# Reworking the hand-over from the node projection phase to the expert jobs: PSUM banks of the last projected tiles, first weight copies, and the last five tiles' norms, rows to send and base rows

A Trainium2 kernel in raw Bass, reviewed for correctness before it was run.

## The reference

~~~python
import numpy as np
import jax
import jax.numpy as jnp
def _softmax(x, axis=-1):
    return jax.nn.softmax(x, axis=axis)
def _gelu(x):
    return jax.nn.gelu(x, approximate=True)
def _silu(x):
    return jax.nn.silu(x)
def _sigmoid(x):
    return jax.nn.sigmoid(x)
def _layernorm(x, axis=-1, eps=1e-05):
    m = jnp.mean(x, axis=axis, keepdims=True)
    v = jnp.var(x, axis=axis, keepdims=True)
    return (x - m) / jnp.sqrt(v + eps)
def _scatter_add(tgt, idx, src, axis=0):
    return tgt.at[idx].add(src)
def _segment_sum(src, seg, n):
    return jax.ops.segment_sum(src, seg, n)
kernel_name = 'mk_gnn_ffn_d1_gnn_r16_15f1ed'
def setup_inputs(seed: int=0):
    np.random.seed(seed)
    _w = jnp.asarray
    def _rec_inputs():
        import jax
        import jax.numpy as jnp
        _gk = jax.random.key(seed)
        x = -0.0003713 + 1 * jax.random.normal(jax.random.fold_in(_gk, 1), (3125, 256), jnp.float32)
        src = jax.random.randint(jax.random.fold_in(_gk, 2), (50000,), 0, 3125, jnp.int32)
        dst = jnp.minimum((3125 * jax.random.uniform(jax.random.fold_in(_gk, 3), (50000,)) ** 2.0).astype(jnp.int32), 49999)
        _o = jnp.argsort(dst, stable=True)
        src = src[_o]
        dst = dst[_o]
        return (x, src, dst)
    x, src, dst = _rec_inputs()
    def _L0_gnn_setup():
        import jax, jax.numpy as jnp
        import numpy as np
        N = 3125
        E = 12500
        H = 8
        C = 256
        IN = 256
        NEG_SLOPE = 0.2
        EPS = 1e-16
        key = jax.random.key(seed)
        k1, k2, k3, k4, k5, k6 = jax.random.split(key, 6)
        glorot = lambda k, shape, fan: jax.random.normal(k, shape, jnp.float32) * np.sqrt(2.0 / fan)
        x = jax.random.normal(k1, (N, IN), jnp.float32)
        edge_index = jax.random.randint(k2, (2, E), 0, N, jnp.int32)
        W = glorot(k3, (IN, H * C), IN + H * C)
        att_src = glorot(k4, (H, C), C)
        att_dst = glorot(k5, (H, C), C)
        bias = jnp.zeros((C,), jnp.float32)
        return {'x': x, 'edge_index': edge_index, 'W': W, 'att_src': att_src, 'att_dst': att_dst, 'bias': bias}
    _L0_gnn_all = _L0_gnn_setup()
    _L0_gnn_in = {k: v for k, v in _L0_gnn_all.items() if k in ('W', 'att_src', 'att_dst', 'bias')}
    del _L0_gnn_all
    def _L0_ffn_setup():
        import jax, jax.numpy as jnp
        import numpy as np
        NUM_EXPERTS = 8
        TOP_K = 2
        B, S, D = (8, 512, 256)
        def _moe(tokens, router_w, w1, b1, w2, b2):
            N = tokens.shape[0]
            E = router_w.shape[0]
            logits = tokens.astype(jnp.float32) @ router_w.astype(jnp.float32).T
            probs = jax.nn.softmax(logits, axis=-1)
            rw, re = jax.lax.top_k(probs, TOP_K)
            if TOP_K > 1:
                rw = rw / jnp.maximum(rw.sum(-1, keepdims=True), 1e-12)
            rw = rw.astype(tokens.dtype)
            combine = jnp.zeros((N, E), tokens.dtype).at[jnp.arange(N)[:, None], re].set(rw)
            out = tokens
            for e in range(E):
                h = jax.nn.gelu(tokens @ w1[e] + b1[e], approximate=False)
                y = h @ w2[e] + b2[e]
                out = out + combine[:, e:e + 1] * y
            return out
        key = jax.random.key(seed)
        ks = jax.random.split(key, 4)
        scale = 1.0 / np.sqrt(D).astype(np.float32)
        return {'input_embeddings': jax.random.normal(ks[0], (B, S, D), jnp.float32), 'router_w': jax.random.normal(ks[1], (NUM_EXPERTS, D), jnp.float32) * scale, 'w1': jax.random.normal(ks[2], (NUM_EXPERTS, D, D), jnp.float32) * scale, 'b1': jnp.zeros((NUM_EXPERTS, D), jnp.float32), 'w2': jax.random.normal(ks[3], (NUM_EXPERTS, D, D), jnp.float32) * scale, 'b2': jnp.zeros((NUM_EXPERTS, D), jnp.float32)}
    _L0_ffn_all = _L0_ffn_setup()
    _L0_ffn_in = {k: v for k, v in _L0_ffn_all.items() if k in ('router_w', 'w1', 'b1', 'w2', 'b2')}
    del _L0_ffn_all
    return {'x': x, 'src': src, 'dst': dst, 'L0_gnn_W': _L0_gnn_in['W'], 'L0_gnn_att_src': _L0_gnn_in['att_src'], 'L0_gnn_att_dst': _L0_gnn_in['att_dst'], 'L0_gnn_bias': _L0_gnn_in['bias'], 'L0_ffn_router_w': _L0_ffn_in['router_w'], 'L0_ffn_w1': _L0_ffn_in['w1'], 'L0_ffn_b1': _L0_ffn_in['b1'], 'L0_ffn_w2': _L0_ffn_in['w2'], 'L0_ffn_b2': _L0_ffn_in['b2']}
def reference(x, src, dst, L0_gnn_W, L0_gnn_att_src, L0_gnn_att_dst, L0_gnn_bias, L0_ffn_router_w, L0_ffn_w1, L0_ffn_b1, L0_ffn_w2, L0_ffn_b2):
    import jax
    import jax.numpy as jnp
    def _L0_gnn_ref(x, edge_index, W, att_src, att_dst, bias):
        import jax, jax.numpy as jnp
        import numpy as np
        N = 3125
        E = 12500
        H = 8
        C = 256
        IN = 256
        NEG_SLOPE = 0.2
        EPS = 1e-16
        h = (x @ W).reshape(N, H, C)
        a_src = jnp.einsum('nhc,hc->nh', h, att_src)
        a_dst = jnp.einsum('nhc,hc->nh', h, att_dst)
        src, dst = (edge_index[0], edge_index[1])
        e = jax.nn.leaky_relu(a_src[src] + a_dst[dst], NEG_SLOPE)
        m = jax.ops.segment_max(e, dst, num_segments=N)
        e = jnp.exp(e - m[dst])
        denom = jax.ops.segment_sum(e, dst, num_segments=N)
        alpha = e / (denom[dst] + EPS)
        msg = h[src] * alpha[:, :, None]
        out = jax.ops.segment_sum(msg, dst, num_segments=N)
        return out.mean(axis=1) + bias
    def _L0_ffn_ref(input_embeddings, router_w, w1, b1, w2, b2):
        import jax, jax.numpy as jnp
        import numpy as np
        NUM_EXPERTS = 8
        TOP_K = 2
        B, S, D = (8, 512, 256)
        def _moe(tokens, router_w, w1, b1, w2, b2):
            N = tokens.shape[0]
            E = router_w.shape[0]
            logits = tokens.astype(jnp.float32) @ router_w.astype(jnp.float32).T
            probs = jax.nn.softmax(logits, axis=-1)
            rw, re = jax.lax.top_k(probs, TOP_K)
            if TOP_K > 1:
                rw = rw / jnp.maximum(rw.sum(-1, keepdims=True), 1e-12)
            rw = rw.astype(tokens.dtype)
            combine = jnp.zeros((N, E), tokens.dtype).at[jnp.arange(N)[:, None], re].set(rw)
            out = tokens
            for e in range(E):
                h = jax.nn.gelu(tokens @ w1[e] + b1[e], approximate=False)
                y = h @ w2[e] + b2[e]
                out = out + combine[:, e:e + 1] * y
            return out
        b, s, d = input_embeddings.shape
        tokens = input_embeddings.reshape(b * s, d)
        return _moe(tokens, router_w, w1, b1, w2, b2).reshape(b, s, d)
    edge_index = jnp.stack([src, dst])
    x = x + _L0_gnn_ref(_layernorm(x, axis=-1), edge_index, L0_gnn_W, L0_gnn_att_src, L0_gnn_att_dst, L0_gnn_bias)
    x = x + _L0_ffn_ref(_layernorm(x, axis=-1)[None], L0_ffn_router_w, L0_ffn_w1, L0_ffn_b1, L0_ffn_w2, L0_ffn_b2)[0]
    return x
_drawn_inputs = setup_inputs
def setup_inputs(seed=0):
    import zlib
    import numpy as np
    out = dict(_drawn_inputs(seed))
    spreads = {'L0_gnn_bias': (0.0, 0.1), 'L0_ffn_b1': (0.0, 0.327), 'L0_ffn_b2': (0.0, 0.1)}
    factors = {'L0_gnn_att_dst': 3.394}
    for name, (base, spread) in spreads.items():
        noise = np.random.default_rng([zlib.crc32(name.encode()), seed]).standard_normal(out[name].shape)
        drawn = base * np.exp(spread * noise) if base else spread * noise
        out[name] = jnp.asarray(drawn.astype(out[name].dtype))
    for name, factor in factors.items():
        out[name] = (out[name] * factor).astype(out[name].dtype)
    return out
~~~

## The kernel before

This version passed the check below.

Parts that the change does not touch are left out, as marked.

~~~python
from contextlib import ExitStack
import concourse.bass as bass
from concourse import mybir
F32 = mybir.dt.float32
I32 = mybir.dt.int32
U8 = mybir.dt.uint8
ALU = mybir.AluOpType
ACT = mybir.ActivationFunctionType
AX_X = mybir.AxisListType.X
PE, POOL, SP = mybir.EngineType.PE, mybir.EngineType.Pool, mybir.EngineType.SP
P = 128
BIG = 1e30
LN_EPS = 1e-5
SOFTMAX_EPS = 1e-16
NEG_SLOPE = 0.2
ACT_ROWS = 2
RSQRT_MAGIC = float(0x5F3759DF)
NEWTON_STEPS = 3
EXP_LOW = -87.0
LOG2E = 1.4426950408889634
ROUND = 12582912.0
EXP2_COEF = [1.53533621e-04, 1.33988746e-03, 9.61843736e-03, 5.55033247e-02, 2.40226479e-01, 6.93147203e-01]
CHUNKS = 16
BLK = 128
GROUP_KB = 3
GROUP_PLAN = ((3, 16),) * 7 + ((2, 16), (2, 12))
QUAD = 4
WORDS = 4
HOME = 32
UNIT = 2
SPREAD = 20
OVER = SPREAD - UNIT
SLOTS = HOME + OVER
ACC_RING = 3
SPREAD_RING = 8
TURN_BLOCKS = 4
TURNED_BANKS = (2, 4, 5, 6)
AHEAD_OF_STRETCHES = 28
SCORES_FIRST = 16
AHEAD_OF_VECTORS = 23
AHEAD_OF_TABLES = 12
FIRST_GATHERS = 40
UNROLL = 5
NORMS = ((0, 5), (5, 10), (10, 15), (15, 20), (20, 23), (23, 25))
FIRST_TILES = 15
FIRST_JOBS = 21
ACT_WEIGHTS = FIRST_JOBS
LAST_SENDS = {3: (20, 21), 4: (22,), 5: (23,), 6: (24,)}
SPANS_BEHIND = 9
BASE_STORES = ((1, 5), (5, 9), (9, 13), (13, 17), (17, 20))
TN_RING = 10
TN_NEAR = 2
RAW_RING = 3
AGG_RING = 3
EARLY = 2
XS_RING = 18
XS_FIRST = 10
FILLS_AHEAD_OF = XS_RING
Y_RING = 5
CLOSE = Y_RING - 1
def gat_moe_kernel(nc, x, src, dst, W, att_src, att_dst, gnn_bias, router_w, w1, b1, w2, b2, out):
    N, D = x.shape
    E = src.shape[0]
    H, C = att_src.shape
    NX = router_w.shape[0]
    TILES = -(-N // P)
    FULL = N // P
    LAST = N - FULL * P
    NB = -(-E // (BLK * 2 * QUAD)) * 2 * QUAD
    EP = NB * BLK
    TURN_ROWS = NB // TURN_BLOCKS
    RUN = TURN_BLOCKS * BLK
    TURN_LAST = E - (TURN_ROWS - 1) * RUN
    HOMES = P // HOME
    LAST_WHOLE = LAST // 16 * 16
    TURN_WHOLE = TURN_ROWS // 16 * 16
    NS = TILES * HOMES
    GB = CHUNKS * GROUP_KB
    ROOM = 2 * GB
    GROUPS = len(GROUP_PLAN)
    WHOLE = sum(kb == GROUP_KB for kb, _ in GROUP_PLAN)
    SHORT = GROUP_PLAN[WHOLE][0] * GROUP_PLAN[WHOLE][1]
    first_of = [sum(kb * ch for kb, ch in GROUP_PLAN[:g]) for g in range(GROUPS + 1)]
    LAST_BLOCKS = first_of[GROUPS] - first_of[GROUPS - 1]
    SLOT0 = -first_of[GROUPS - 1] % ROOM
    LOOPED = (WHOLE - 1) // 2 * 2 - 2
    GL = GROUP_KB * BLK
    PIECES = 2 * CHUNKS + 1
# ... lines 89 to 95 left out
    BANK = 512 // (UNIT * H)
    MAX_PLACE = (ACC_RING - 1) * BANK + HOME // UNIT - 1
    assert MAX_PLACE < 128 and UNIT == 2 and BANK == 32 and NS < 128
    ROW = D + H
    OVER_AT = HOME * H
    DUMMY_AT = SLOTS * H
    HOME_COLS = 2 * SLOTS * H
    node_table = nc.dram_tensor("node_table", [TILES * P, ROW], F32).ap()
    score_table = nc.dram_tensor("score_table", [SPREAD + TILES * P + 1, H], F32).ap()
    STRETCHES = TILES * P // UNIT
    stretch_table = nc.dram_tensor("stretch_table", [STRETCHES, SPREAD * H], F32).ap()
    dst_table = nc.dram_tensor("dst_table", [EP], I32).ap()
    agg_table = nc.dram_tensor("agg_table", [NS, P, HOME_COLS], F32).ap()
    CAP = TILES * P + P
    JOBS = 2 * N // P + NX
    SLOT_ROWS = NX * CAP + P
    ROUND_JOBS = (range(FIRST_JOBS), range(FIRST_JOBS, JOBS))
    assert FIRST_JOBS <= -(-(2 * (FIRST_TILES * P - P + LAST) - NX * (P - 1)) // P) and FIRST_TILES % UNROLL == 0
    assert Y_RING == len(BASE_STORES) and BASE_STORES[-1][1] == TILES - UNROLL
    SLOT = D + 4
    ROUND_TILES = (FIRST_TILES, TILES)
    NOBODY = 2 ** 16
    assert N <= NOBODY
    slot_table = nc.dram_tensor("slot_table", [SLOT_ROWS + 2 * P, SLOT], F32).ap()
    MIRROR = TILES * P - 1
    with ExitStack() as ctx:
        def sb(name, shape, dt=F32):
            return ctx.enter_context(nc.sbuf_tensor(name, shape, dt))
        def sem(name):
            return ctx.enter_context(nc.semaphore(name))
        CN = C + NX
        RING = ROOM * ROW + 2 * H * NX
# ... lines 128 to 146 left out
        AGG = 2 * H * P
        RAW = HOMES * HOME_COLS
# ... lines 149 to 178 left out
        SCAN = GL + 5
        NSCAN = 10
        QUADS = NB // QUAD
        STAGE = HOME_COLS
# ... lines 183 to 210 left out
        ARENA = o
# ... lines 212 to 342 left out
        WINDOW = max(len(js) for js in ROUND_JOBS)
# ... lines 344 to 354 left out
        banks = ctx.enter_context(nc.psum_tensor("banks", [P, 8, 512], F32))
# ... lines 356 to 361 left out
        JOIN_AT, FACTORS_AT, OLD_AT = GL, GL, GL + 64
# ... lines 363 to 381 left out
        BASES, BIAS_ROWS, HOME_ROWS, STEP_COLS, STEPS = range(1, 6)
# ... lines 383 to 405 left out
        alpha_scan, alphaT_done, alpha_ready, rescaled = (
            sem("alpha_scan"), sem("alphaT_done"), sem("alpha_ready"), sem("rescaled"))
        spread_ready, block_done = sem("spread_ready"), sem("block_done")
        far_rows_ready, far_done, extra_rel_ready, extra_hot_ready, extra_ready, extra_done = (
            sem("far_rows_ready"), sem("far_done"), sem("extra_rel_ready"), sem("extra_hot_ready"), sem("extra_ready"),
# ... lines 411 to 415 left out
        bias_added = sem("bias_added")
        proj_done, y1_ready, tn_ready, norms_ready = (
            sem("proj_done"), sem("y1_ready"), sem("tn_ready"), sem("norms_ready"))
        shift_ready, exp_ready = sem("shift_ready"), sem("exp_ready")
        base_done = sem("base_done")
# ... lines 421 to 429 left out
        xs_earlier += [3] + [1] * (len(in_nodes) - 1)
        assert len(xs_in) == len(xs_earlier) == XS_RING
        def xs_landed(j):
            return 16 * (xs_earlier[j % XS_RING] + j // XS_RING + 1)
        w1_ready, xs_turned, xsT_ready, up_done, h_ready, down_done, y_ready = (
            sem("w1_ready"), sem("xs_turned"), sem("xsT_ready"), sem("up_done"), sem("h_ready"), sem("down_done"),
            sem("y_ready"))
        y_sent = [sem(f"y_sent{j}") for j in range(Y_RING)]
        out_stored, end_stored = sem("out_stored"), sem("end_stored")
        def proj_bank(t):
            return (3, 7)[t] if t < 2 else (t - 2) % 4
        def y_landed(j):
            return 16 * (j // Y_RING + 2)
        LAST_Q = TILES // UNROLL - 1
        SHIFTS = {(q + 1) * UNROLL + (1 if q < LAST_Q - 1 else 0): q for q in range(LAST_Q)}
        PICKS = {t + 1: q for t, q in SHIFTS.items()}
        POSITIONS_AFTER = {t + 1: q for t, q in PICKS.items()}
        PLACES = {t + 1: q for t, q in POSITIONS_AFTER.items()}
        assert max(PLACES) == TILES - 2 and FIRST_TILES + UNROLL in SHIFTS and TILES - 3 not in (*SHIFTS, *PICKS, *PLACES)
        POSITIONS, COUNTS = slice(256, 256 + UNROLL * NX), slice(384, 384 + NX)
        def rows_of(t):
            return TILES - 1 - t
        def slot_of(b):
            return (b + SLOT0) % ROOM
        def kb_of(g):
            return GROUP_PLAN[g][0]
        def chunks_of(g):
            return GROUP_PLAN[g][1]
        def blocks_of(g):
            return chunks_of(g) * kb_of(g)
        def far_by(g):
            return 16 * sum(blocks_of(i) for i in range(g % 2, g + 1, 2))
        def got_of(g):
            return g % 2 if g < GROUPS - 2 else g - GROUPS + 4
        def got_by(g):
            return 16 * sum(blocks_of(i) for i in range(g + 1) if got_of(i) == got_of(g))
        FIRST_LOADS = kb_of(0) + kb_of(WHOLE)
        SCORE_PARTS = ((0, SCORES_FIRST), (SCORES_FIRST, TILES))
        def score_bank(a, t):
            return 1 if a else 7 if t >= SCORES_FIRST else 0
        block = ctx.enter_context(nc.Block())
        @block.sync
        def _(sp):
# ... lines 473 to 561 left out
            def load_raw(t):
# ... lines 563 to 570 left out
                elif t == RAW_RING - 1:
                    sp.wait_ge(block_done, NB + 1)
                sp.dma_start(raw[j].rearrange("p v k n h -> p v (k n h)"),
                             agg_table[t * HOMES:(t + 1) * HOMES, :, :].rearrange("v p n -> p v n")).then_inc(raw_in[j], 16)
            def load_nodes(i):
                t0, t1 = TILES - (i + 1) * UNROLL, min(FULL, TILES - i * UNROLL)
                sp.dma_start(x_all[:, t0:t1, :], x[t0 * P:t1 * P, :].rearrange("(t p) d -> p t d", p=P))\
                    .then_inc(in_nodes[i], 16)
            sp.wait_ge(block_done, first_of[GROUPS - 2] + 1)
            for k in range(2):
                sp.dma_start(W_sb[:, k, :, 0:C], W[k * P:(k + 1) * P, :].rearrange("p (h n) -> p h n", h=H)).then_inc(in_proj_w, 16)
            load_raw(0)
            sp.wait_ge(block_done, first_of[GROUPS - 2] + 2)
            load_raw(1)
            sp.wait_ge(block_done, first_of[GROUPS - 1] + 1)
            load_nodes(0)
            sp.wait_ge(last_rows_zeroed, 2)
            sp.dma_start(x_all[0:LAST_WHOLE, FULL, :], x[FULL * P:FULL * P + LAST_WHOLE, :]).then_inc(in_nodes[0], 16)
            sp.dma_start(x_all[LAST_WHOLE:LAST, FULL, :], x[FULL * P + LAST_WHOLE:N, :]).then_inc(in_nodes[0], 16)
            for t in range(2, TILES):
# ... lines 591 to 593 left out
                elif t - 6 < NX:
                    e = t - 6
                    sp.dma_start(w1_sb[:, e, :, :], w1[e].rearrange("(k p) n -> p k n", p=P)).then_inc(in_weights, 16)
                    sp.dma_start(w2_sb[:, e, :, :], w2[e].rearrange("(k p) n -> p k n", p=P)).then_inc(in_weights, 16)
                elif t - 6 == NX:
                    sp.dma_start(b2_bc.rearrange("p e n -> p (e n)"), b2.rearrange("e n -> (e n)").partition_broadcast(P))\
# ... lines 600 to 611 left out
            for j in range(TN_RING):
                sp.wait_ge(sent[j], 16 * 2 * ((FIRST_TILES - j + TN_RING - 1) // TN_RING))
            sp.wait_ge(agg_over, TILES - 1)
            sp.wait_ge(agg_own, TILES - 2 - EARLY)
# ... lines 616 to 643 left out
        def _(pool):
# ... lines 645 to 683 left out
            def gather(g, first, last):
                for s in range(first, last):
                    if g >= 2 and s % QUAD == 0:
                        pool.wait_ge(block_done, first_of[g] - ROOM + s + QUAD + 1)
                    b = first_of[g] + s
                    pool.indirect_dma_start(rows[:, slot_of(b), :], None, node_table,
# ... lines 690 to 785 left out
            far_groups(GROUPS - 2, GROUPS - 1)
            pool.wait_ge(block_done, first_of[GROUPS - 1] + 1)
            pool.memset(x_all[:, FULL, :], 0.0).then_inc(last_rows_zeroed, 1)
            pool.wait_ge(in_small, 16 * 3)
            for t in range(TILES):
                if t % UNROLL == 0:
                    i = t // UNROLL
                    pool.wait_ge(in_nodes[i], 16 * (3 if i == 0 else 1))
                pool.tensor_tensor(x_all[:, rows_of(t), :], x_all[:, rows_of(t), :], bias_bc[:, :], ALU.add).then_inc(bias_added, 1)
            def number(t):
                pool.wait_ge(tn_ready, t + 1)
                pool.tensor_copy(tn[t % TN_RING][:, D:D + 1].bitcast(I32), node_ids_i[:, rows_of(t):rows_of(t) + 1]).then_inc(pool_mark, 1)
# ... lines 798 to 809 left out
            def add_results(j):
                ahead = range(max(0, j - CLOSE), j)
                new = nc.values_load_multi_w_load_instructions(
                    job_wait[0:1, j, :], engines=[POOL], min_val=0, max_val=16,
                    skip_runtime_bounds_check_because="the table holds nothing but 0 and 16")[1]
                at_least = [pool.snap((new[CLOSE - (j - i)] & 16) + (y_landed(i) - 16)) for i in ahead]
                for n, i in zip(at_least, ahead):
                    pool.wait_ge(y_sent[i % Y_RING], n)
                pool.sem_inc(pool_mark, 1)
                pool.wait_ge(y_ready, j + 1)
                pool.indirect_dma_start(out, bass.IndirectOffsetOnAxis(xs[j % XS_RING][:, D:D + 1].bitcast(I32), 0),
                                        ybuf[j % Y_RING], None, bounds_check=N - 1, oob_is_err=False, compute_op=ALU.add)\
                    .then_inc(y_sent[j % Y_RING], 16)
            for q in range(TILES // UNROLL):
                tiles = range(q * UNROLL, (q + 1) * UNROLL)
                for t in tiles:
                    number(t)
                    for i in range(Y_RING):
                        if t + 1 == BASE_STORES[i][1]:
                            store_base(i)
                if q < TILES // UNROLL - 1:
                    pool.wait_ge(slots_ready, q + 1)
                    for t in tiles:
                        tag(t)
                    for t in tiles:
                        send(t)
            pool.wait_ge(jobs_ready, 1)
            pool.wait_ge(job_waits_ready, 1)
            pool.wait_ge(end_stored, 32)
            for i in range(Y_RING):
                pool.wait_ge(y_sent[i], 16)
            for j in range(FIRST_JOBS):
                if j == min(LAST_SENDS):
                    pool.wait_ge(slots_ready, TILES // UNROLL)
                    for t in range(TILES - UNROLL, TILES):
                        tag(t)
                for t in LAST_SENDS.get(j, ()):
                    send(t)
                add_results(j)
            pool.wait_ge(out_stored, 16)
            pool.wait_ge(jobs_ready, 2)
            pool.wait_ge(job_waits_ready, 2)
            for j in range(FIRST_JOBS, JOBS):
                add_results(j)
        @block.tensor
        def _(pe):
            pe.sem_inc(block_done, 1)
            pe.sem_inc(extra_done, 2)
            pe.sem_inc(far_done, 2)
# ... lines 859 to 867 left out
            def turn_x(pair):
                if pair >= len(TURNED_BANKS):
                    pe.wait_ge(xT_ready, pair - len(TURNED_BANKS) + 1)
                for t in range(2 * pair, min(TILES, 2 * pair + 2)):
                    i = t // UNROLL
                    pe.wait_ge(in_x[i], 16 * (1 if i < TILES // UNROLL - 1 else 3))
                    for k in range(2):
                        at = t % 2 * D + k * P
# ... lines 876 to 919 left out
            W_PARTS = 2 * H * C // P
# ... lines 921 to 983 left out
            def group(g, quad, slot, ring, size, nxt, steps):
# ... lines 985 to 997 left out
                with pe.If(is_far < 1):
                    for q in range(size // QUAD):
# ... lines 1000 to 1011 left out
                        for s in range(QUAD):
# ... lines 1013 to 1019 left out
                            add_block(at, rows[:, (slot + q * QUAD + s) % ROOM, :], spread[:, (ring + q) % SPREAD_RING * QUAD + s, :])\
                                .then_inc(block_done, 1)
                        softmax_step(q + 1)
                with pe.Else():
                    before_g = pe.value_load(far_before[0:1, bass.ds(g, 1)], min_val=0, max_val=NB)
                    with pe.Fori(0, size // 2) as s:
                        for e in range(2):
# ... lines 1027 to 1035 left out
                            pe.wait_ge(spread_ready, quad + (s // (QUAD // 2)) + 1)
                            add_block(at, far_rows[:, e, :], spread[:, bass.ds(in_ring, 1), :]).then_inc(block_done, 1)
                            with pe.If(more > 0):
                                with pe.Fori(0, more) as d:
# ... lines 1040 to 1061 left out
            for g in range(LOOPED, GROUPS):
                if g == GROUPS - 1:
                    pe.drain().then_inc(whole_done, 1)
                group(g, first_of[g] // QUAD, slot_of(first_of[g]), first_of[g] // QUAD % SPREAD_RING, blocks_of(g), min(g + 1, GROUPS - 1),
                      steps_of.get(g, (5, 9, 12, 12)))
            pe.wait_ge(in_proj_w, 16 * 2)
            pe.wait_ge(w_router_placed, 1)
            pe.wait_ge(consts_ready, 5)
            pe.wait_ge(in_small, 16 * 3)
            def project(t):
                pe.wait_ge(agg_over, t + 1)
                if t >= EARLY:
# ... lines 1074 to 1076 left out
                if t >= 4:
                    pe.wait_ge(y1_ready, t - 3)
                for k in range(2):
                    for h in range(H):
                        m = pe.matmul(bank[proj_bank(t)][:, 0:CN], aggt[t % AGG_RING][:, k * H + h, :], W_sb[:, k, h, :],
                                      start=(k == 0 and h == 0), stop=(k == 1 and h == H - 1))
                m.then_inc(proj_done, 1)
            def positions(q):
                pe.wait_ge(taken_ready, q + 1)
                t1 = (q + 1) * UNROLL
                if t1 in (FIRST_TILES, TILES):
                    pe.matmul(bank[7][:, COUNTS], ones_sq[:, :], taken[:, t1, :], start=True, stop=True)
                    pe.matmul(bank[6][:, 0:t1 * NX], ones_sq[:, :], taken[:, 0:t1, :].rearrange("p t e -> p (t e)"), start=True, stop=True)
# ... lines 1090 to 1093 left out
                pe.wait_ge(tiles_counted, n + 1)
                for i in range(2):
                    m = pe.matmul(bank[6][0:1, 256 + 64 * i:256 + 64 * i + len(ROUND_JOBS[n])], tile_of[:, i:i + 1],
                                  ident[:, 0:len(ROUND_JOBS[n])], start=True, stop=True)
                m.then_inc(tiles_turned, 1)
            def turn_xs(j):
                pe.wait_ge(xs_in[j % XS_RING], xs_landed(j))
                if j >= 2:
                    pe.wait_ge(xsT_ready, j - 1)
                elif j == 0:
                    pe.wait_ge(y1_ready, TILES - 2)
                for k in range(2):
                    m = pe.transpose(xsT_bank[j % 2][:, k * P:(k + 1) * P], xs[j % XS_RING][:, k * P:(k + 1) * P], ident[:, :])
                m.then_inc(xs_turned, 1)
            def up(j):
                pe.wait_ge(w1_ready, j + 1)
                if j < 2:
                    pe.wait_ge(y1_ready, TILES - 1 + j)
                pe.wait_ge(xsT_ready, j + 1)
                if j >= 2:
                    pe.wait_ge(h_ready, j - 1)
                for f in range(2):
                    for k in range(2):
                        m = pe.matmul(h_bank[j % 2][:, f * P:(f + 1) * P],
                                      w1_now[j % 2][:, k, f * P:(f + 1) * P],
                                      xsT[j % 2][:, k, :], start=(k == 0), stop=(k == 1))
                m.then_inc(up_done, 1)
            def down(j):
                if j == FIRST_JOBS:
                    pe.wait_ge(jobs_ready, 2)
                e = pe.value_load(job_expert[0:1, j:j + 1], min_val=0, max_val=NX - 1)
                pe.wait_ge(h_ready, j + 1)
                if j >= 2:
                    pe.wait_ge(y_ready, j - 1)
                for f in range(2):
                    m = pe.matmul(y_bank[j % 2][:, 0:D], h_sb[j % 2][:, f, :],
                                  w2_sb[:, bass.ds(e, 1), f, :].rearrange("p e n -> p (e n)"),
                                  start=(f == 0), stop=(f == 1))
                m.then_inc(down_done, 1)
            for t in range(TILES - 1):
                project(t)
                if t in POSITIONS_AFTER:
                    positions(POSITIONS_AFTER[t])
                if t == FIRST_TILES + UNROLL + 1:
                    turn_tiles(0)
            pe.wait_ge(jobs_ready, 1)
            turn_xs(0)
            turn_xs(1)
            project(TILES - 1)
            pe.wait_ge(in_weights, 16 * 2 * NX)
            up(0)
            up(1)
            turn_xs(2)
            down(0)
            for j in range(1, JOBS):
                if j + 1 < JOBS:
                    up(j + 1)
                if j + 2 < JOBS:
                    turn_xs(j + 2)
                down(j)
                if j == 3:
                    positions(TILES // UNROLL - 1)
                elif j == SPANS_BEHIND:
                    turn_tiles(1)
        @block.scalar
        def _(act):
# ... lines 1160 to 1197 left out
            for v in range(NS):
                j, n = v % ACC_RING, v // ACC_RING
                act.wait_ge(acc_free, v + 1)
                act.wait_ge(block_done, now[0])
                act.wait_ge(extra_done, now[1])
                act.wait_ge(rescaled, now[2])
# ... lines 1204 to 1216 left out
            def own_part(t):
                act.wait_ge(raw_in[t % RAW_RING], 16 * (t // RAW_RING + 1))
                if t >= AGG_RING:
                    act.wait_ge(proj_done, t - AGG_RING + 1)
                elif t == 2:
                    for j in range(ACC_RING):
                        act.wait_ge(stage_out[j], 16 * ((NS - j + ACC_RING - 1) // ACC_RING))
# ... lines 1224 to 1227 left out
                a.then_inc(agg_own, 1)
            def rows_to_send(t):
                act.wait_ge(norms_ready, sum(start <= t for start, _ in NORMS))
                if t >= TN_RING:
                    act.wait_ge(sent[t % TN_RING], 16 * 2 * (t // TN_RING))
                act.activation(tn[t % TN_RING][:, 0:D], x_all[:, rows_of(t), :], ACT.Identity, bias=half[:, t:t + 1],
                               scale=rstd[:, t:t + 1]).then_inc(tn_ready, 1)
            def base(t):
                act.wait_ge(tn_ready, t + 1)
                act.activation(x_all[:, rows_of(t), :], x_all[:, rows_of(t), :], ACT.Identity, bias=half[:, t:t + 1],
                               scale=inv_tmp[:, t:t + 1]).then_inc(base_done, 1)
            def exps(q):
                act.wait_ge(shift_ready, q + 1)
                act.activation(logits[:, :, :], logits[:, :, :], ACT.Exp).then_inc(exp_ready, 1)
            def copy_xsT(j):
                act.wait_ge(xs_turned, j + 1)
                if j >= 2:
                    act.wait_ge(up_done, j - 1)
                act.copy(xsT[j % 2][:, :, :], xsT_bank[j % 2][:, 0:D].rearrange("p (k n) -> p k n", k=2)).then_inc(xsT_ready, 1)
            def gelus(j):
                if j == FIRST_JOBS:
                    act.wait_ge(jobs_ready, 2)
                e = act.value_load(job_expert[0:1, j:j + 1], min_val=0, max_val=NX - 1)
                act.wait_ge(up_done, j + 1)
                if j >= 2:
                    act.wait_ge(down_done, j - 1)
                for f in range(2):
                    g = act.activation(h_sb[j % 2][:, f, :], h_bank[j % 2][:, f * P:(f + 1) * P], ACT.Gelu,
                                       bias=b1_sb[:, bass.ds(e, 1), f:f + 1].rearrange("p e n -> p (e n)"))
                g.then_inc(h_ready, 1)
                act.wait_ge(weight_ready, j + 1)
                if j >= 3:
                    act.wait_ge(y_ready, j - 2)
                act.activation(b2_now[j % 3], b2_bc[:, bass.ds(e, 1), :].rearrange("p e n -> p (e n)"), ACT.Copy,
                               scale=job_w[j % 3][:, 1:2]).then_inc(b2_ready, 1)
            def bring_w1(j):
                e = act.value_load(job_expert[0:1, j:j + 1], min_val=0, max_val=NX - 1)
                act.wait_ge(up_done, j - 1)
                act.copy(w1_now[j % 2][:, :, :], w1_sb[:, bass.ds(e, 1), :, :].rearrange("p e k n -> p (e k) n")).then_inc(w1_ready, 1)
            for t in range(TILES):
                if t in PICKS:
                    exps(PICKS[t])
                if t + 2 < TILES:
                    own_part(t + 2)
                if t and t % UNROLL == 0:
                    for n in range(t - UNROLL, t):
                        rows_to_send(n)
                    for n in range(t - UNROLL, t):
                        base(n)
            for t in range(TILES - UNROLL, TILES - 2):
                rows_to_send(t)
            for t in range(TILES - UNROLL, TILES - 2):
                base(t)
            act.wait_ge(jobs_ready, 1)
            act.wait_ge(in_b2, 16)
            copy_xsT(0)
            copy_xsT(1)
            gelus(0)
            act.wait_ge(in_weights, 16 * 2 * NX)
            bring_w1(2)
            copy_xsT(2)
            gelus(1)
            bring_w1(3)
            exps(TILES // UNROLL - 1)
            for t in range(TILES - 2, TILES):
                rows_to_send(t)
            for t in range(TILES - 2, TILES):
                base(t)
            copy_xsT(3)
            for j in range(2, JOBS):
                gelus(j)
                if j + 2 < ACT_WEIGHTS:
                    bring_w1(j + 2)
                if j + 2 < JOBS:
                    copy_xsT(j + 2)
        @block.vector
        def _(dve):
            count = [0]
            def link(ins):
                count[0] += 1
                ins.then_inc(dve_chain, 1)
# ... lines 1309 to 1318 left out
            def exp(to, x, scaled, u, n, r, q):
                link(dve.tensor_scalar(scaled, x, LOG2E, EXP_LOW * LOG2E, ALU.mult, ALU.max))
                link(dve.tensor_scalar(n, scaled, ROUND, ROUND, ALU.add, ALU.subtract))
                link(dve.tensor_tensor(r, scaled, n, ALU.subtract))
# ... lines 1323 to 1370 left out
            for t in range(TILES):
                if t % UNROLL == 0:
                    i = t // UNROLL
                    dve.wait_ge(in_x[i], 16 * (1 if i < TILES // UNROLL - 1 else 3))
                if t == UNROLL:
                    center_va(0)
# ... lines 1377 to 1545 left out
            def flags(g):
# ... lines 1547 to 1549 left out
                line = dst_scan[g % 2]
                dve.wait_ge(in_scan[g % 2], 16 * (2 if g == 0 else g // 2 + 1 + (g % 2 == 0) + (g == GROUPS - 1)))
                dve.tensor_tensor(keep[:, 0:n + 1], line[:, 0:n + 1], line[:, 1:n + 2], ALU.is_equal).then_inc(scan_read, 1)
                dve.wait_ge(scan_read, g + 1)
# ... lines 1554 to 1587 left out
            def local_softmax(g):
# ... lines 1589 to 1591 left out
                F, M, U, V, R = (b[:, 0:n] for b in (buf_F, buf_M, buf_U, buf_N, buf_R))
# ... lines 1593 to 1614 left out
            def join_pieces(g):
# ... lines 1616 to 1619 left out
                F, X, U, V, R, Q = (b[:, :] for b in (piece_f, piece_x, piece_u, piece_n, piece_r, piece_q))
                M, S = piece_m[:, :], piece_s[:, :]
# ... lines 1622 to 1635 left out
            def weigh(g):
                keep, first_mask, last_mask, hot, ends, inner = masks(g)
                n = kb_of(g) * BLK
                X, T = buf_X[:, 0:n], buf_R[:, 0:n]
# ... lines 1640 to 1654 left out
            def rescale(g, at, cols):
                if g > 0:
                    dve.wait_ge(block_done, first_of[g] + 1)
                    if g == GROUPS - 1:
                        dve.wait_ge(whole_done, 1)
# ... lines 1660 to 1667 left out
            def spreads(g):
                keep, first_mask, last_mask, hot, ends, inner = masks(g)
                for q in range(blocks_of(g) // QUAD):
                    quad = first_of[g] // QUAD + q
                    if quad >= SPREAD_RING:
                        dve.wait_ge(block_done, (quad - SPREAD_RING + 1) * QUAD + 1)
                    s = quad % SPREAD_RING * QUAD
                    dve.tensor_tensor(
# ... lines 1676 to 1699 left out
            def over_part(t):
                j = t % RAW_RING
                dve.wait_ge(raw_in[j], 16 * (t // RAW_RING + 1))
                if t == 1:
                    dve.wait_ge(block_done, NB + 1)
                if t >= AGG_RING:
                    dve.wait_ge(proj_done, t - AGG_RING + 1)
# ... lines 1707 to 1727 left out
            def add_node(t):
# ... lines 1729 to 1732 left out
                dve.scalar_tensor_tensor(x_all[:, rows_of(t), :], bank[proj_bank(t)][:, 0:D], 1.0 / H, x_all[:, rows_of(t), :], ALU.mult, ALU.add)\
                    .then_inc(y1_ready, 1)
                dve.wait_ge(y1_ready, t + 1)
                link(dve.bn_stats(stats[:, t, :], x_all[:, rows_of(t), :]))
            def normalise(t0, tiles):
                a = slice(t0, t0 + tiles)
                link(dve.tensor_tensor(mean[:, a], stats[:, a, 1], stats[:, a, 4], ALU.add))
# ... lines 1740 to 1747 left out
                dve.tensor_scalar(inv_tmp[:, a], rstd[:, a], 1.0, None, ALU.add).then_inc(norms_ready, 1)
                dve.wait_ge(norms_ready, [stop for _, stop in NORMS].index(t0 + tiles) + 1)
            def parts(q):
                tiles = slice(q * UNROLL, (q + 1) * UNROLL)
# ... lines 1752 to 1810 left out
            def count_jobs(n):
                if n == 0:
                    dve.wait_ge(pos_done, FIRST_TILES // UNROLL)
                    link(dve.tensor_tensor(counts[:, :], bank[7][:, COUNTS], slot_base[:, :], ALU.subtract))
                    link(dve.tensor_copy(counts_i[:, :], counts[:, :]))
# ... lines 1816 to 1872 left out
            def waits(n):
# ... lines 1874 to 1876 left out
                def ahead_of(i):
                    line = spans[:, i, 0:jobs]
                    return bass.AP(tensor=line.tensor, offset=line.offset, ap=[line.ap[0], [1, jobs], [1, CLOSE]])
                def wide(v):
                    return v.unsqueeze(2).to_broadcast([1, jobs, CLOSE])
                dve.wait_ge(tiles_turned, n + 1)
                turned = bank[6][0:1, 256:384].rearrange("p (i j) -> p i j", i=2)[:, :, 0:jobs]
# ... lines 1884 to 1886 left out
                A, B = meets[:, 0:jobs, :], meets_back[:, 0:jobs, :]
# ... lines 1888 to 1900 left out
            link(dve.memset(spans[:, 1, 0:CLOSE], float(TILES)))
            link(dve.memset(zero_rows[:, :], 0.0))
            dve.memset(zero_rows[:, D:D + 1].bitcast(I32), NOBODY).then_inc(fills_ready, 1)
            expert_of = {}
            def read_expert(j):
                expert_of[j] = (dve.value_load(job_expert[0:1, j:j + 1], min_val=0, max_val=NX - 1))
            def bring_w1(j):
                if j == ACT_WEIGHTS:
                    dve.wait_ge(w1_ready, j)
                if j >= 2:
                    dve.wait_ge(up_done, j - 1)
                dve.tensor_scalar(w1_now[j % 2][:, :, :],
                                  w1_sb[:, bass.ds(expert_of[j], 1), :, :].rearrange("p e k n -> p (e k) n"),
                                  ones_sq[:, 0:1], None, ALU.mult).then_inc(w1_ready, 1)
            def weigh_rows(j):
                x, w = xs[j % XS_RING], job_w[j % 3]
                dve.wait_ge(xs_in[j % XS_RING], xs_landed(j))
                if j >= 3:
                    dve.wait_ge(y_ready, j - 2)
                link(dve.scalar_tensor_tensor(w[:, 0:1], x[:, D + 1:D + 2], job_rev[:, j:j + 1], x[:, D + 3:D + 4],
                                              ALU.is_equal, ALU.mult))
                dve.tensor_tensor(w[:, 1:2], w[:, 0:1], x[:, D + 2:D + 3], ALU.add).then_inc(weight_ready, 1)
                dve.wait_ge(weight_ready, j + 1)
            def results(j):
                if ACT_WEIGHTS <= j + 2 < JOBS:
                    bring_w1(j + 2)
                if ACT_WEIGHTS <= j + 3 < JOBS:
                    read_expert(j + 3)
                if j >= Y_RING:
                    dve.wait_ge(y_sent[j % Y_RING], y_landed(j - Y_RING))
# ... lines 1931 to 1934 left out
                if j + 2 < JOBS:
                    weigh_rows(j + 2)
            def normalise_five(t):
                for t0, t1 in NORMS:
                    if t + 1 == t1 and t1 - t0 == UNROLL:
                        normalise(t0, UNROLL)
            for t in range(TILES):
                if t + 2 < TILES:
                    over_part(t + 2)
                if t == TILES - 2:
                    places_in_lists(LAST_Q - 1)
                    normalise(TILES - UNROLL, UNROLL - 2)
                    dve.wait_ge(in_weights, 16 * 2 * NX)
                    for j in range(2):
                        read_expert(j)
                    bring_w1(0)
                    bring_w1(1)
                elif t == TILES - 3:
                    waits(0)
                elif t in SHIFTS:
                    shift_logits(SHIFTS[t])
                    if t == FIRST_TILES + UNROLL:
                        count_jobs(0)
                        job_lists(0)
                        job_rows(0)
                        job_tiles(0)
                        job_experts(0)
                elif t in PICKS:
                    first_pick(PICKS[t])
                    second_pick(PICKS[t])
                    pick_weights(PICKS[t])
                elif t in PLACES:
                    places_in_lists(PLACES[t])
                elif t == TILES - 1:
                    weigh_rows(0)
                    weigh_rows(1)
                add_node(t)
                normalise_five(t)
            normalise(TILES - 2, 2)
            shift_logits(LAST_Q)
            results(0)
            first_pick(LAST_Q)
            results(1)
            second_pick(LAST_Q)
            results(2)
            pick_weights(LAST_Q)
            places_in_lists(LAST_Q)
            results(3)
            count_jobs(1)
            results(4)
            job_lists(1)
            results(5)
            job_rows(1)
            results(6)
            job_tiles(1)
            job_experts(1)
            dve.wait_ge(jobs_ready, 2)
            results(7)
            results(8)
            waits(1)
            for j in range(9, JOBS):
                results(j)
_INS = ['x', 'src', 'dst', 'L0_gnn_W', 'L0_gnn_att_src', 'L0_gnn_att_dst', 'L0_gnn_bias', 'L0_ffn_router_w',
        'L0_ffn_w1', 'L0_ffn_b1', 'L0_ffn_w2', 'L0_ffn_b2']
def kernel(**inputs):
# ... lines 2000 to 2005 left out
    for name in _INS:
        a = _np.ascontiguousarray(inputs[name])
        arrays[f"in_{name}"] = a
        args.append(nc.dram_tensor(f"in_{name}", a.shape, _mybir.dt.from_np(a.dtype), kind="ExternalInput").ap())
    args.append(nc.dram_tensor("out_0", inputs['x'].shape, _mybir.dt.float32, kind="ExternalOutput").ap())
    gat_moe_kernel(nc, *args)
    r = _run(nc, [arrays], core_ids=[0])
    return r.results[0]["out_0"]
~~~

## The change

The change starts the first expert jobs before the last node tiles are finished. The last three projections move to banks 4, 2 and 5, so the transposes and the first up-projection can take banks 0, 3 and 1 early, and each first use waits only for the add that empties its bank. The Scalar engine now copies the first two jobs' `w1`, and the last five tiles are normalised as one group after the first result. Their `rows_to_send`, numbering and base rows move in among the jobs.

~~~diff
--- before.py
+++ after.py
@@ -40,9 +40,9 @@
 AHEAD_OF_VECTORS = 23
 AHEAD_OF_TABLES = 12
 FIRST_GATHERS = 40
 UNROLL = 5
-NORMS = ((0, 5), (5, 10), (10, 15), (15, 20), (20, 23), (23, 25))
+NORMS = ((0, 5), (5, 10), (10, 15), (15, 20), (20, 25))
 FIRST_TILES = 15
 FIRST_JOBS = 21
 ACT_WEIGHTS = FIRST_JOBS
 LAST_SENDS = {3: (20, 21), 4: (22,), 5: (23,), 6: (24,)}
@@ -435,13 +435,15 @@
             sem("w1_ready"), sem("xs_turned"), sem("xsT_ready"), sem("up_done"), sem("h_ready"), sem("down_done"),
             sem("y_ready"))
         y_sent = [sem(f"y_sent{j}") for j in range(Y_RING)]
         out_stored, end_stored = sem("out_stored"), sem("end_stored")
+        LAST_BANKS = {TILES - 3: 4, TILES - 2: 2, TILES - 1: 5}
         def proj_bank(t):
-            return (3, 7)[t] if t < 2 else (t - 2) % 4
+            return (3, 7)[t] if t < 2 else LAST_BANKS.get(t, (t - 2) % 4)
         def y_landed(j):
             return 16 * (j // Y_RING + 2)
         LAST_Q = TILES // UNROLL - 1
+        assert [proj_bank(t) for t in range(TILES - 7, TILES)] == [0, 1, 2, 3, 4, 2, 5]
         SHIFTS = {(q + 1) * UNROLL + (1 if q < LAST_Q - 1 else 0): q for q in range(LAST_Q)}
         PICKS = {t + 1: q for t, q in SHIFTS.items()}
         POSITIONS_AFTER = {t + 1: q for t, q in PICKS.items()}
         PLACES = {t + 1: q for t, q in POSITIONS_AFTER.items()}
@@ -822,9 +824,10 @@
                     .then_inc(y_sent[j % Y_RING], 16)
             for q in range(TILES // UNROLL):
                 tiles = range(q * UNROLL, (q + 1) * UNROLL)
                 for t in tiles:
-                    number(t)
+                    if q < TILES // UNROLL - 1:
+                        number(t)
                     for i in range(Y_RING):
                         if t + 1 == BASE_STORES[i][1]:
                             store_base(i)
                 if q < TILES // UNROLL - 1:
@@ -839,8 +842,10 @@
             for i in range(Y_RING):
                 pool.wait_ge(y_sent[i], 16)
             for j in range(FIRST_JOBS):
                 if j == min(LAST_SENDS):
+                    for t in range(TILES - UNROLL, TILES):
+                        number(t)
                     pool.wait_ge(slots_ready, TILES // UNROLL)
                     for t in range(TILES - UNROLL, TILES):
                         tag(t)
                 for t in LAST_SENDS.get(j, ()):
@@ -1099,17 +1104,17 @@
             def turn_xs(j):
                 pe.wait_ge(xs_in[j % XS_RING], xs_landed(j))
                 if j >= 2:
                     pe.wait_ge(xsT_ready, j - 1)
-                elif j == 0:
-                    pe.wait_ge(y1_ready, TILES - 2)
+                else:
+                    pe.wait_ge(y1_ready, (TILES - 6, TILES - 3)[j])
                 for k in range(2):
                     m = pe.transpose(xsT_bank[j % 2][:, k * P:(k + 1) * P], xs[j % XS_RING][:, k * P:(k + 1) * P], ident[:, :])
                 m.then_inc(xs_turned, 1)
             def up(j):
                 pe.wait_ge(w1_ready, j + 1)
                 if j < 2:
-                    pe.wait_ge(y1_ready, TILES - 1 + j)
+                    pe.wait_ge(y1_ready, (TILES - 5, TILES - 1)[j])
                 pe.wait_ge(xsT_ready, j + 1)
                 if j >= 2:
                     pe.wait_ge(h_ready, j - 1)
                 for f in range(2):
@@ -1124,28 +1129,32 @@
                 e = pe.value_load(job_expert[0:1, j:j + 1], min_val=0, max_val=NX - 1)
                 pe.wait_ge(h_ready, j + 1)
                 if j >= 2:
                     pe.wait_ge(y_ready, j - 1)
+                else:
+                    pe.wait_ge(y1_ready, (TILES - 2, TILES)[j])
                 for f in range(2):
                     m = pe.matmul(y_bank[j % 2][:, 0:D], h_sb[j % 2][:, f, :],
                                   w2_sb[:, bass.ds(e, 1), f, :].rearrange("p e n -> p (e n)"),
                                   start=(f == 0), stop=(f == 1))
                 m.then_inc(down_done, 1)
-            for t in range(TILES - 1):
+            for t in range(TILES - 2):
                 project(t)
                 if t in POSITIONS_AFTER:
                     positions(POSITIONS_AFTER[t])
                 if t == FIRST_TILES + UNROLL + 1:
                     turn_tiles(0)
+            assert max(POSITIONS_AFTER) < TILES - 2 and FIRST_TILES + UNROLL + 1 < TILES - 2
+            project(TILES - 2)
             pe.wait_ge(jobs_ready, 1)
             turn_xs(0)
             turn_xs(1)
-            project(TILES - 1)
             pe.wait_ge(in_weights, 16 * 2 * NX)
             up(0)
+            project(TILES - 1)
+            down(0)
+            turn_xs(2)
             up(1)
-            turn_xs(2)
-            down(0)
             for j in range(1, JOBS):
                 if j + 1 < JOBS:
                     up(j + 1)
                 if j + 2 < JOBS:
@@ -1261,9 +1270,10 @@
                 act.activation(b2_now[j % 3], b2_bc[:, bass.ds(e, 1), :].rearrange("p e n -> p (e n)"), ACT.Copy,
                                scale=job_w[j % 3][:, 1:2]).then_inc(b2_ready, 1)
             def bring_w1(j):
                 e = act.value_load(job_expert[0:1, j:j + 1], min_val=0, max_val=NX - 1)
-                act.wait_ge(up_done, j - 1)
+                if j >= 2:
+                    act.wait_ge(up_done, j - 1)
                 act.copy(w1_now[j % 2][:, :, :], w1_sb[:, bass.ds(e, 1), :, :].rearrange("p e k n -> p (e k) n")).then_inc(w1_ready, 1)
             for t in range(TILES):
                 if t in PICKS:
                     exps(PICKS[t])
@@ -1273,30 +1283,30 @@
                     for n in range(t - UNROLL, t):
                         rows_to_send(n)
                     for n in range(t - UNROLL, t):
                         base(n)
-            for t in range(TILES - UNROLL, TILES - 2):
-                rows_to_send(t)
-            for t in range(TILES - UNROLL, TILES - 2):
-                base(t)
             act.wait_ge(jobs_ready, 1)
+            act.wait_ge(in_weights, 16 * 2 * NX)
+            act.wait_ge(block_done, NB + 1)
+            bring_w1(0)
+            bring_w1(1)
             act.wait_ge(in_b2, 16)
             copy_xsT(0)
             copy_xsT(1)
             gelus(0)
-            act.wait_ge(in_weights, 16 * 2 * NX)
             bring_w1(2)
             copy_xsT(2)
             gelus(1)
             bring_w1(3)
-            exps(TILES // UNROLL - 1)
-            for t in range(TILES - 2, TILES):
-                rows_to_send(t)
-            for t in range(TILES - 2, TILES):
-                base(t)
             copy_xsT(3)
             for j in range(2, JOBS):
+                if j == 3:
+                    exps(TILES // UNROLL - 1)
+                    for t in range(TILES - UNROLL, TILES):
+                        rows_to_send(t)
                 gelus(j)
+                if 3 <= j < UNROLL + 3:
+                    base(TILES - UNROLL + j - 3)
                 if j + 2 < ACT_WEIGHTS:
                     bring_w1(j + 2)
                 if j + 2 < JOBS:
                     copy_xsT(j + 2)
@@ -1906,10 +1916,9 @@
                 expert_of[j] = (dve.value_load(job_expert[0:1, j:j + 1], min_val=0, max_val=NX - 1))
             def bring_w1(j):
                 if j == ACT_WEIGHTS:
                     dve.wait_ge(w1_ready, j)
-                if j >= 2:
-                    dve.wait_ge(up_done, j - 1)
+                dve.wait_ge(up_done, j - 1)
                 dve.tensor_scalar(w1_now[j % 2][:, :, :],
                                   w1_sb[:, bass.ds(expert_of[j], 1), :, :].rearrange("p e k n -> p (e k) n"),
                                   ones_sq[:, 0:1], None, ALU.mult).then_inc(w1_ready, 1)
             def weigh_rows(j):
@@ -1941,17 +1950,12 @@
             for t in range(TILES):
                 if t + 2 < TILES:
                     over_part(t + 2)
                 if t == TILES - 2:
+                    waits(0)
+                    dve.wait_ge(in_weights, 16 * 2 * NX)
+                elif t == TILES - 3:
                     places_in_lists(LAST_Q - 1)
-                    normalise(TILES - UNROLL, UNROLL - 2)
-                    dve.wait_ge(in_weights, 16 * 2 * NX)
-                    for j in range(2):
-                        read_expert(j)
-                    bring_w1(0)
-                    bring_w1(1)
-                elif t == TILES - 3:
-                    waits(0)
                 elif t in SHIFTS:
                     shift_logits(SHIFTS[t])
                     if t == FIRST_TILES + UNROLL:
                         count_jobs(0)
@@ -1968,19 +1972,20 @@
                 elif t == TILES - 1:
                     weigh_rows(0)
                     weigh_rows(1)
                 add_node(t)
-                normalise_five(t)
-            normalise(TILES - 2, 2)
+                if t < TILES - 1:
+                    normalise_five(t)
+            results(0)
+            normalise(TILES - UNROLL, UNROLL)
+            results(1)
             shift_logits(LAST_Q)
-            results(0)
             first_pick(LAST_Q)
-            results(1)
+            results(2)
             second_pick(LAST_Q)
-            results(2)
             pick_weights(LAST_Q)
+            results(3)
             places_in_lists(LAST_Q)
-            results(3)
             count_jobs(1)
             results(4)
             job_lists(1)
             results(5)
~~~

## The check

The check is the build for the chip, then a run in the instruction-level simulator with its race detector on. The run must end, and the outputs must be finite and agree with the reference within bounds. The ways it can end:

A. it passes
B. a data race: two accesses to the same memory (SBUF, PSUM or DRAM) that nothing orders, a PSUM bank conflict among them
C. a semaphore race: a wait that different increments can meet, or an increment or clear that is not ordered with a wait and can change what the wait sees
D. deadlock or hang: instructions wait on each other for ever, whether the build finds the cycle, the simulator stops, or the run times out
E. NaN or inf turns up in an output or on the way
F. wrong values: finite, but they differ from the reference by more than the check allows
G. a read of memory that was never written or still holds another tile's data, or an access out of bounds
H. the build refuses the kernel: no space, an operand or instruction that the hardware rules do not allow, or a check of the builder such as low-precision accumulation
I. the chip stops the program with an error

## The review, before the run

Here TILES=25, LAST_Q=4, FIRST_JOBS=21 and JOBS=56.

**PSUM banks.** `proj_bank` gives 0, 1, 2, 3, 4, 2, 5 for tiles 18 to 24, and the new assert confirms it. The old and new thresholds together imply xsT banks 0 and 3, h banks 1 and 2, y banks 4 and 5.
- `turn_xs(0)` waits for `y1_ready` 19, so tile 18 has left bank 0.
- `turn_xs(1)` waits for 22, so tile 21 has left bank 3.
- `up(0)` waits for 20 (tile 19, bank 1), and `up(1)` for 24 (tile 23, bank 2).
- `down(0)` waits for 23 (tile 22, bank 4), and `down(1)` for 25 (tile 24, bank 5).

The doubtful one is `project(23)`. It reuses bank 2 after tile 20, but `pe.wait_ge(y1_ready, t - 3)` asks only for 20, one short. The wait for `agg_over` 24 closes it. `over_part(23)` runs in Vector trip 21, after `add_node(20)` and its own `dve.wait_ge(y1_ready, t + 1)`. `project(24)` finds no earlier projection in bank 5.

**Positions and waits.** `places_in_lists(3)` now runs in Vector trip 22, before `add_node(22)`. It needs `positions(3)`, issued after `project(22)`. That projection needs `over_part(22)`, `own_part(22)` and `y1_ready` 19, all available. `waits(0)` in trip 23 needs `turn_tiles(0)`, which follows `project(21)`. `positions(3)` has t1=20, so its visible bank 6 write is skipped.

**Possible cycles.** `project(24)` now sits behind `up(0)`.
- `up(0)` needs `w1_ready` 1 and `xsT_ready` 1 from Scalar. Scalar needs `jobs_ready`, the weight loads and `turn_xs(0)`, none of which needs `project(24)`.
- `gelus(0)` raises `h_ready` before it waits for `weight_ready`, and `weigh_rows(0)` precedes `add_node(24)`.
- `copy_xsT(2)` needs `turn_xs(2)`, behind `down(0)` and `project(24)`; `own_part(24)` ran in Scalar trip 22.
- `exps(4)` at job 3 needs `shift_logits(4)`, which follows `results(1)`; `gelus(1)` is earlier.
- `positions(4)` follows `down(3)`, and `places_in_lists(4)` follows `results(3)`, which needs nothing of Tensor behind `down(3)`.
- Pool's `number(20..24)` at job 3 needs `tn_ready` 25. `rows_to_send` supplies it after `normalise(20, 5)`, which follows `results(0)`. Vector first needs Pool's additions at `results(5)`, which wants job 0.
- The skipped `number` calls drop no `store_base`, since the last one is at tile 19.

**Counts.** `norms_ready` reaches 5, matching the five NORMS entries. `sent` must reach 64 for tiles 20 to 24, which the sends of tiles 10 to 14 give. Scalar raises `w1_ready` for jobs 0 to 20, and Vector waits for 21 before adding its own. Vector's `read_expert(21)` still runs in `results(18)`, and `expert_of[0]` and `[1]` are no longer used. `base` covers tiles 20 to 24 at jobs 3 to 7. `base(24)` needs loaded rows through job 8, inside XS_FIRST=10 and the ring of 18. `out_stored` is wanted only at job 21.

**SBUF reuse.** `w1_now` now has Scalar as its first writer. `act.wait_ge(block_done, NB + 1)` covers the edge phase, and `jobs_ready` 1 covers Vector through most of trip 20. `x_all` is safe because `rows_to_send` waits for the norms, which follow every `bn_stats`.

**Least trust.** Two old orderings are gone. Scalar used to see `norms_ready` 5 before its first job write, which put it after `over_part(24)`. `gelus(0)` used to follow `project(24)`. If `xsT`, `h_sb` or `w1_now` shared arena bytes with `raw[0]`, `aggt` or `W_sb`, that would now race. The old `w1_now` and `xsT` writes were already unordered with `project(24)`, so those two cannot lie over `W_sb` or `aggt[0]`. For `h_sb` only the layout left out could tell. The other blind spot is whether `send` depends on an absolute `pool_mark` count. `add_results` also bumps that semaphore, which suggests nobody waits on it.

**Numerics.** A Scalar fp32 copy replaces a multiply by one, so values stay the same.

A 70%, B 16%, C 2%, D 6%, E 1%, F 2%, G 1%, H 1%, I 1%.

Forecast: A.

## The result

The version passed the check. It also gave the right result on a Trainium2 chip.

## Which parts matter

Each of these was run through the same check:

- the change without its part at lines 1277 to 1299 (from `for t in range(TILES - UNROLL, TILES - 2):`) of the kernel before: deadlocked ("DeadlockException: Deadlock detected! / simulate(): machine quiescent with 8 timeline(s) still parked — deadlock: /   core 0 I-18926: parked on SemWait { wait: SyncWait { sync_type: semaphore, id: 242, ant_name: Some("w1_ready"), wait_mode: sem_ge_imm, wait_value: Some(1), wait_reg: None }, receive_overhead_ns: 12 }")
- the change without its part at lines 1910 to 1982 (from `if j >= 2:`) of the kernel before: was refused by the build ("ValueError: 23 is not in list /   line 2021, in kernel: gat_moe_kernel(nc, *args) /   line 1313, in gat_moe_kernel: @block.vector")

## Why

With `TILES` 25, the riskiest change is that the expert jobs take over PSUM banks while the last projections are still in flight. The tables naming the job banks are left out. The old and new thresholds together point to transposes in banks 0 and 3 and up in 1 and 2; the new waits in `down`, which had none before, point to banks 4 and 5.

**Bank hand-over.** `proj_bank` puts tiles 18 to 24 in banks 0, 1, 2, 3, 4, 2, 5. Each first job use waits for the add that empties its bank:
- `turn_xs` waits for `(TILES - 6, TILES - 3)[j]`, that is 19 and 22, so tiles 18 and 21 are out of banks 0 and 3.
- `up` waits for `(TILES - 5, TILES - 1)[j]`, that is 20 and 24, so tiles 19 and 23 are out of banks 1 and 2.
- `down` waits for `(TILES - 2, TILES)[j]`, that is 23 and 25, so tiles 22 and 24 are out of banks 4 and 5.

The new waits in `down` are needed. The wait of `project(24)` for `agg_over` 25 shows only that Vector reached `over_part(24)` in trip 22, before `add_node(22)`. Without 23, `down(0)` could write bank 4 while that add reads it (not run).

**Bank 2 twice.** `project(23)` follows tile 20 in bank 2, but `pe.wait_ge(y1_ready, t - 3)` asks for 20, one short. The wait for `agg_over` 24 supplies the missing step. `over_part(23)` opens Vector trip 21, after `add_node(20)` and its `dve.wait_ge(y1_ready, t + 1)`.

**No cycle around `project(TILES - 1)`.** Tensor runs `up(0)`, `project(24)`, `down(0)`, `turn_xs(2)`, `up(1)`. Before `gelus(0)`, Scalar brings the weights of jobs 0 and 1 and copies two transposes, none of which needs tile 24. A Tensor wait for `y1_ready` 25 ahead of `project(24)` would never be met; the only Tensor wait for 25 in the printed code is in `down(1)`, behind it.

**The run without the Scalar part** shows why the weight copies and the late norms must move together.
- Tensor order there: `up(0)` with its wait for `w1_ready` 1, then `project(24)`, then `down(0)`.
- Scalar order there: `rows_to_send(20)` with its wait for `norms_ready` 5, later `gelus(0)`, then `bring_w1(2)`, its first increment of `w1_ready`.
- Vector order there: `add_node(24)`, `results(0)`, then `normalise(TILES - UNROLL, UNROLL)`, which gives the fifth `norms_ready`.

Tensor waits for a copy behind Scalar's norms wait. Scalar waits for norms behind Vector's use of tile 24. Vector waits for a projection behind `up(0)`. A shorter cycle lies beneath: `bring_w1(2)` follows `gelus(0)`, which needs `up(0)`. The message prints only one of eight parked timelines. Its `w1_ready` with value 1 fits `up(0)` alone in the printed code.

**The run without the Vector part** stopped in the build. The old call `normalise(TILES - UNROLL, UNROLL - 2)` looks up stop 23 in a `NORMS` that now ends at 25. It tells nothing of that version's timing.

**The last five tiles.** Vector gives the fifth `norms_ready` after `results(0)` and shifts the logits after `results(1)`. Scalar asks for both at job 3, after `gelus(2)`. Pool numbers the tiles at job 3, after adding jobs 0 to 2; Vector first waits for Pool's additions in `results(5)`. The guard `if t < TILES - 1` keeps `normalise_five` from making the same call in the last trip.

**Not settled.** No run removes a single bank wait alone, or the `block_done` wait while keeping `bring_w1(0)`. The arena layout is left out, so the pass shows that no unordered overlap was found, but not whether separate bytes or ordering prevents it.

## On a chip

This version also gave the right result on a Trainium2 chip, though the number of runs is not shown. By the Trainium skill's page "PSUM — Partial Sum Buffer", the chip does not arbitrate two engines on one bank and quadrant: it raises an error and may return wrong data. One good run at one timing therefore cannot stand in for the waits.

## The review in hindsight

The forecast was right. Two steps decided it. One matched all six first uses of the job banks against the tile that last held each bank. The other found that the `y1_ready` wait of `project(23)` is one short and closed it with `agg_over` 24, where stopping at the printed wait would have led to a race forecast.

The cycle list also held. It noted that `up(0)` needs `w1_ready` 1 from Scalar and that nothing Scalar does before that depends on `project(24)`. The run without the Scalar part parked on that very semaphore and value.

The doubt about `h_sb`, `raw` and `aggt` sharing bytes was fair, because the layout is not printed; the check found no race there. One small gap: the review counted `norms_ready` to 5 without naming the guard `if t < TILES - 1`. Now that the last group has width `UNROLL`, `normalise_five` would otherwise call `normalise` in the last trip as well.

## What to carry to other kernels

When a first copy moves from one engine to another, check that the new engine reaches it before any wait that depends on its consumer; with only one side moved here, the consumer parked for ever. When a group table such as `NORMS` changes, find every call that looks its stops up: here a stale one was refused by the build, but one whose stop is still in the table would not be refused by that lookup. When PSUM banks change hands early, list the last reader of each bank and name the wait that orders it before the next write, since the chip does not arbitrate.
